# A change to a kernel

A Trainium2 kernel in raw Bass. Each change is traced through the code before it is run; then its result is given, and at the end why.

## The inputs

The reference program's inputs, by name, type and shape:

~~~text
x: float32 [1, 128, 256]
ctx_1024: float32 [1, 12544, 256]
L0_xattn_Wqkv: float32 [768, 256]
L0_xattn_Wout: float32 [256, 256]
L0_xattn_b_out: float32 [256]
L0_xattn_Wgate: float32 [256, 256]
L0_xattn_b_gate: float32 [256]
L0_xattn_gamma: float32 [256]
L0_xattn_beta: float32 [256]
L0_attn_wq: float32 [256, 256]
L0_attn_wk: float32 [256, 256]
L0_attn_wv: float32 [256, 256]
L0_attn_wo: float32 [256, 256]
L0_attn_gq: float32 [256]
L0_attn_gk: float32 [256]
L0_attn_gv: float32 [256]
L0_attn_go: float32 [256]
L0_ffn_w1: float32 [1024, 256]
L0_ffn_b1: float32 [1024]
L0_ffn_w2: float32 [256, 1024]
L0_ffn_b2: float32 [256]
~~~

## The kernel

This version passes the check below. Parts that the changes do not touch are left out, as marked.

~~~python
from contextlib import ExitStack
import numpy as np
import concourse.bass as bass
from concourse import mybir
F32 = mybir.dt.float32
F16 = mybir.dt.float16
BF16 = mybir.dt.bfloat16
ALU = mybir.AluOpType
ACT = mybir.ActivationFunctionType
AX_X = mybir.AxisListType.X
RMAX = bass.bass_isa.ReduceOp.max
P = 128
D = 256
C = D // P
H = 16
HD = D // H
PAIRS = H // 2
T = 12544 // P
# ... lines 19 to 22 left out
VW = 32
HID = 1024
HC = HID // P
RING = 4
X_SCALE = 16.0
W_SCALE = 32.0
S_SCALE = 16.0
LN_EPS = 1e-5
RMS_EPS = 1e-6
ROUND = 12582912.0
NEG = -1e30
M_SCALE = 256.0
# ... lines 35 to 51 stand in the diff
def halves_swapped(ap):
    return ap.rearrange("p (h u e) -> p h u e", u=2, e=8)[:, :, ::-1, :]
# ... lines 54 to 57 left out
def perceiver_block(nc, A, out):
    with ExitStack() as ctx:
        def sb(name, shape, dt=F32):
            return ctx.enter_context(nc.sbuf_tensor(name, shape, dt))
        def ps(name, shape, dt=F32):
            return ctx.enter_context(nc.psum_tensor(name, shape, dt))
        def sem(name):
            return ctx.enter_context(nc.semaphore(name))
# ... lines 66 to 80 left out
        vt = sb("vt", [P, RING, H, VW])
# ... lines 82 to 86 left out
        cols = sb("cols", [P, 2 * C + HC])
        rows = sb("rows", [P, 7, D])
        idf = sb("idf", [P, P])
        idh = sb("idh", [P, P], F16)
        idb = sb("idb", [P, P], BF16)
        masks = sb("masks", [P, 2 + 8 + P])
        hmask = masks[:, 0:2]
        hmask8 = masks[:, 2:10]
        causal = masks[:, 10:10 + P]
        mhalf = sb("mhalf", [P, 1])
        ones = sb("ones", [P, P])
        crow = sb("crow", [P, 3 * D])
        ck = sb("ck", [P, D])
        xs = sb("xs", [P, D])
        res = sb("res", [P, D])
        st = sb("st", [P, 6])
        smv = sb("smv", [P, 2])
        sva = sb("sva", [P, 1])
        srs = sb("srs", [P, 1])
        tT = sb("tT", [P, C, P])
        qr = sb("qr", [P, D])
        norms = sb("norms", [P, 3 * H])
        roots = sb("roots", [P, 3 * H])
        kbnd = sb("kbnd", [P, H])
        bnd = sb("bnd", [P, H])
        bmx = sb("bmx", [P, 2])
        nbias = sb("nbias", [P, 1])
        flag = sb("flag", [P, 1], mybir.dt.int32)
# ... lines 115 to 126 stand in the diff
        alpha1 = sb("alpha1", [P, HC])
        flat = ctx_sb[:, :, :].rearrange("p t c -> p (t c)")
        used = [0]
        def late(n):
            used[0] += n
            assert used[0] <= T * D
            return flat[:, used[0] - n:used[0]]
        wog = late(4 * D).rearrange("p (w c n) -> p w c n", w=2, c=C)
# ... lines 135 to 157 stand in the diff
        betab = late(C * P).rearrange("p (c n) -> p c n", c=C)
        sq = late(C * D).rearrange("p (c n) -> p c n", c=C)
        xq, qb, qc, qs, csq, qsq = [late(D) for _ in range(6)]
        qp = late(3 * P).bitcast(F16).rearrange("p (a w n) -> p a w n", a=PAIRS, w=3)
# ... lines 162 to 168 left out
        g_max, g_run, g_one = late(H), late(H), late(2)
        g_row = late(P // 2).bitcast(F16)
        psS = [ps(f"psS{i}", [P, 8 * P]) for i in range(2)]
        psO = ps("psO", [P, 4 * P])
# ... lines 173 to 181 stand in the diff
        stats_s, mv_s, va_s, rs_s = [sem(n) for n in ("stats_s", "mv_s", "va_s", "rs_s")]
        xn_s, xhi_s, xlo_s, xt_ps, xt_sb = [sem(n) for n in ("xn_s", "xhi_s", "xlo_s", "xt_ps", "xt_sb")]
        kv_ps, kb_s, v_s, kc_s, ks_s, kr_s = [sem(n) for n in ("kv_ps", "kb_s", "v_s", "kc_s", "ks_s", "kr_s")]
        khi_s, klo_s, kt_ps, kt_sb = [sem(n) for n in ("khi_s", "klo_s", "kt_ps", "kt_sb")]
        sc_ps = [sem(f"sc_ps{i}") for i in range(2)]
# ... lines 187 to 194 stand in the diff
        GDVE = "st pad mv va xn hi lo xT kb kc ks kr khi khi2 klo khat mx0 mx1 run".split()
        GPE = "xT kv kT sc".split()
# ... lines 197 to 220 left out
        def _(sp):
            cv = A["ctx"].rearrange("(t p) c -> p t c", p=P)
# ... lines 223 to 244 left out
            AHEAD = 5
            FULL = T // RING
# ... lines 247 to 249 left out
            def group_tables(i):
                for k in range(RING):
                    tables(i * RING + k, k)
# ... lines 253 to 255 left out
            for k in range(1, RING):
                sp.dma_start(qhat[0:96, k, :], qhat[0:96, 0, :]).then_inc(qh_in, 16)
            sp.wait_ge(dve_s, dve("flag"))
            with sp.If(sp.value_load(flag[0:1, 0:1]) > 0):
                exact_maximum()
            with sp.Fori(1, FULL - AHEAD) as i:
                tokens(i + AHEAD)
# ... lines 263 to 277 stand in the diff
        @block.gpsimd
        def _(g):
            g.memset(mhalf[:], -0.5)
            g.memset(vt[:].rearrange("p r h n -> p (r h n)"), 0.0).then_inc(pool_s, 1)
# ... lines 282 to 290 stand in the diff
                    rsqrt("x2_rs", "x2_va")
                if t == -4:
# ... lines 293 to 319 left out
            def exact_maximum():
                g.wait_ge(dve_s, dve("flag"))
                with g.If(g.value_load(flag[0:1, 0:1]) > 0):
                    with g.Fori(0, T) as t:
                        g.wait_ge(gdve_s, gdve(t, "va"))
# ... lines 325 to 332 stand in the diff
            a.dma_start(xs[:], A["x"][0]).then_inc(x_in, 16)
            a.dma_start(cols[:], A["cols"]).then_inc(cols_in, 16)
            a.dma_start(wkvq[:, :, 0:2 * D], A["wkvT"].rearrange("(c p) n -> p c n", p=P)).then_inc(wkv_in, 16)
            a.dma_start(wkvq[:, :, 2 * D:3 * D], A["wqT"].rearrange("(c p) n -> p c n", p=P)).then_inc(wq_in, 16)
            a.dma_start(idf[:], A["idf"]).then_inc(id_in, 16)
# ... lines 338 to 358 left out
            def slot(t, k, group):
# ... lines 360 to 374 left out
                if live(t + 2):
# ... lines 376 to 381 left out
                    a.activation(vt[:, r, :, 0:HD], psKV[:, D:2 * D].rearrange("p (h e) -> p h e", h=H), ACT.Copy,
                                 scale=1.0 / (X_SCALE * W_SCALE)).then_inc(v_s, 1)
                if live(t):
                    exps(t, k, 1)
            def exps(t, k, s):
# ... lines 387 to 389 left out
                if begun(t - 2):
                    a.wait_ge(pv_s[s], t - 1)
# ... lines 392 to 415 stand in the diff
                return te.matmul(o, l, r, start=start, stop=stop, **kw)
            def turn(name, dst, src, ident):
                for c in range(C):
                    ins = te.transpose(dst[:, c * P:(c + 1) * P], src[:, c * P:(c + 1) * P], ident)
                ins.then_inc(pe_s, 1)
# ... lines 421 to 431 left out
            def before(t):
# ... lines 433 to 441 left out
                if t == -1:
                    te.wait_ge(dve_s, dve("qlo"))
                    for p in range(PAIRS):
                        ins = te.transpose(psO[:, :].bitcast(F16)[0:96, p * P:(p + 1) * P], qp[:, p].rearrange("p w n -> p (w n)"), idh[:])
# ... lines 446 to 451 stand in the diff
                    with te.Fori(0, T) as t:
                        te.wait_ge(gdve_s, gdve(t, "lo"))
                        for j in range(4):
                            ins = te.transpose(psO[:, :].bitcast(F16)[:, j * P:(j + 1) * P], g_split[:, j // 2, (j % 2) * P:(j % 2 + 1) * P], idh[:])
# ... lines 456 to 539 left out
            def heads_back(name, src_ready):
                te.wait_ge(dve_s, dve(src_ready))
# ... lines 542 to 618 stand in the diff
        def _(v):
            def tt(o, x, y, op):
                return v.tensor_tensor(o, x, y, op)
            def ts(o, x, s1, s2, op0, op1=ALU.bypass):
                if s2 is None:
                    return v.tensor_scalar(o, x, s1, None, op0)
                return v.tensor_scalar(o, x, s1, s2, op0, op1)
            def magnitude(o, x):
                return v.scalar_tensor_tensor(out=o, in0=x, scalar=-1.0, in1=x, op0=ALU.mult, op1=ALU.max)
# ... lines 628 to 642 left out
            def before(t):
# ... lines 644 to 666 left out
                if t == -3:
# ... lines 668 to 672 left out
                    tt(qc.rearrange("p (h e) -> p h e", h=H), qb.rearrange("p (h e) -> p h e", h=H),
                       over_heads(rope[:, 0:1, 0:HD]), ALU.mult).then_inc(dve_s, 1)
                if t == -2:
# ... lines 676 to 682 stand in the diff
                    v.tensor_reduce(norms[:, H:2 * H], psS[1][:, 0:D].rearrange("p (h e) -> p h e", h=H), AX_X, ALU.add).then_inc(dve_s, 1)
                    v.wait_ge(act_s, act("csq"))
                    v.tensor_reduce(norms[:, 2 * H:3 * H], csq.rearrange("p (h e) -> p h e", h=H), AX_X, ALU.add).then_inc(dve_s, 1)
                    v.wait_ge(act_s, act("qsq"))
                    v.tensor_reduce(norms[:, 0:H], qsq.rearrange("p (h e) -> p h e", h=H), AX_X, ALU.add).then_inc(dve_s, 1)
                if t == -1:
# ... lines 689 to 699 left out
                    v.tensor_reduce(bmx[:, 0:1], bnd[:], AX_X, ALU.max).then_inc(dve_s, 1)
                if t == 0:
                    v.wait_ge(pool_s, pool("bmax"))
                    ts(nbias[:], bmx[:, 1:2], -HD ** -0.5, -1.0, ALU.mult, ALU.add).then_inc(dve_s, 1)
                    ts(flag[:], bmx[:, 1:2], SAFE * HD ** 0.5, None, ALU.is_gt).then_inc(dve_s, 1)
# ... lines 705 to 710 stand in the diff
                v.memset(g_q[MROW:MROW + 1, :], 0.0)
# ... lines 712 to 813 left out
            def weighted(tag_r, tag_a, dst):
                o4 = psS[0][:, 0:4 * P].rearrange("p (h n) -> p h n", h=H)
                v.reciprocal(rden[:], o4[:, :, HD]).then_inc(dve_s, 1)
                v.wait_ge(dve_s, dve(tag_r))
                tt(dst.rearrange("p (h e) -> p h e", h=H), o4[:, :, 0:HD],
                             rden[:].unsqueeze(2).to_broadcast([P, H, HD]), ALU.mult).then_inc(dve_s, 1)
# ... lines 820 to 978 stand in the diff
    dist = np.abs(pos[None, :] - pos[:, None])
    bias = (np.exp(-dist * f(0.1)) - dist * f(0.05)).astype(f)
    at = ((np.arange(T * P, dtype=f) + f(0.5)) * f(P / (T * P)) - f(0.5)).astype(f)
# ... lines 982 to 1003 left out
def kernel(**inputs):
    import concourse.bacc as bacc
    from concourse.bass_utils import run_bass_kernel_spmd
    I = {n: np.asarray(v) for n, v in inputs.items()}
    x3 = lambda n: I["L0_" + n]
# ... lines 1009 to 1015 left out
    arrays = {
# ... lines 1017 to 1022 left out
        "wog": np.stack([chunks(x3("xattn_Wout")), chunks(x3("xattn_Wgate"))], axis=1),
# ... lines 1024 to 1029 stand in the diff
        "idh": np.eye(P, dtype=np.float16),
        "masks": masks,
# ... lines 1032 to 1037 left out
    A = {n: nc.dram_tensor(f"in_{n}", v.shape, mybir.dt.from_np(v.dtype), kind="ExternalInput").ap() for n, v in arrays.items()}
# ... lines 1039 to 1042 left out
~~~

## The check

Each version is built for the chip and then run in the instruction-level simulator with its race detector on. The run must end, and the outputs must be finite and agree with the reference within bounds. A version can fail by a data race, a semaphore race, a deadlock, NaN or inf, wrong values, a read of memory that it has not written, or a refusal by the build. The simulator fills memory that was never written with NaN and refuses most reads of bytes that still belong to an earlier tile.

## Change 1, to the kernel above

~~~diff
--- before.py
+++ after.py
@@ -35,17 +35,18 @@
 SAFE = 36.0
 def steps(names):
     names = names.split()
+    assert len(names) == len(set(names))
     return lambda name: names.index(name) + 1
 DVE_STEPS = """ones x_st x_mv x_va res x2_st x2_mv x2_va betab wgkv wgq xq kvlo ck qb qc qr qlo nw nc nq
     qhat kbnd bnd bmax nbias flag
-    osb idb rden att attc attT ae aeT z e1 gate dd dg x1 l1_st l1_mv l1_va h
-    wab wabs ws ws2 wr wt0 wt1 wtern ab1 ab2 alpha1 alpha2
-    rva hn rn mx mxc rsc sc cod0 cod1 cod codT tw q3 qkT0 qbd0 qkT1 qbd1 vv0 vv
-    sm smx smd pT osb2 rden2 y yva yn yrn ymx ymxc yrsc ysc ycod0 ycod1 ycod ycodT ytw yo x2
-    l2_st l2_mv l2_va l2 l2T oa ob out"""
-ACT_STEPS = "kvhi wsq xqT crow csq qhi qsq roots ez sg1 sg2 hsq ex ysq ge"
-PE_STEPS = """crow xqT q bnd qT oT attT ae aeT z wsum alpha1 alpha2
-    codT q3 qkT0 qkT1 sc pT o2 oT2 ycodT yo l2T hid out"""
+    idb cmask wab0 wab1 al10 ws ws2 wt0 wt1 wtern al11 alpha1 al2 osb dg0 dg1 alpha2
+    rden att attc attT ae aeT dd xr z dg x1 l1_st l1_mv l1_va h hv rva u mx mxc rr sc cq ck3 cv codq codk codv tw0 tw
+    codkT q2lo klo kT qbT mx0 sub0 mx1 sub1 mx2 sub2 mx3 sub3 pT3 rden2 y yu ymx yva ymxc yrr ysc yc ycod ycodT ytw0 ytw x2
+    l2_st l2_mv l2_va l2 x2b l2lo l2T oa out"""
+ACT_STEPS = """kvhi wsq xqT crow csq qhi qsq roots sg1 sg2 sigt gate expt
+    codqT codvT q2hi khi vv qaT ex0 ex1 pT0 ex2 pT1 ex3 pT2 ysq gelt l2hi"""
+PE_STEPS = """crow xqT q bnd qT wsum alpha2 oT attT ae aeT z
+    codqT codkT q3 k3 codvT v3 qaT qbT kT sc0 sc1 sc2 sc3 pT0 pT1 pT2 pT3 o2 ycodT yo l2T out"""
 POOL_STEPS = "vt0 vt x_rs x2_rs qs bmax l1_rs h_rs y_rs l2_rs"
 PRODS = ((0, 0), (0, 1), (1, 0), (1, 1), (2, 0), (3, 0))
 FIRST, LOOP0, LOOP1, LAST = -6, 4, 92, T + 1
@@ -115,12 +116,17 @@
         rden = sb("rden", [P, H])
         junk = sb("junk", [P, D])
         sqs = sb("sqs", [P, 1])
+        rms = sb("rms", [P, 1])
+        hvar = sb("hvar", [P, 1])
         mx3 = sb("mx3", [P, 3])
         mc3 = sb("mc3", [P, 3])
         ri3 = sb("ri3", [P, 3])
         sc3 = sb("sc3", [P, 3])
         tw = sb("tw", [P, 3])
         smx = sb("smx", [P, H])
+        warm = sb("warm", [P, 1])
+        al2 = sb("al2", [P, C])
+        cmask = sb("cmask", [P, P], BF16)
         wabs = sb("wabs", [P, 4])
         wsc = sb("wsc", [P, 4])
         wsr = sb("wsr", [P, 4])
@@ -135,23 +141,28 @@
         wat = late(8 * D).rearrange("p (w c n) -> p w c n", w=4, c=C)
         w1 = late(C * HID).rearrange("p (c n) -> p c n", c=C)
         w2 = late(HC * D).rearrange("p (c n) -> p c n", c=HC)
+        w1n = late(HC * D).rearrange("p (n c) -> p n c", n=HC)
+        w2n = late(C * HID).rearrange("p (c n) -> p c n", c=C)
         LATE_TILES = used[0] // D
         watt = late(4 * D).bitcast(BF16).rearrange("p (w c n) -> p w c n", w=4, c=C)
-        big = late(H * P)
-        big2 = late(H * P)
-        qbd = late(2 * 8 * P).rearrange("p (c h q) -> p c h q", c=C, h=8)
-        qkT = late(4 * P).rearrange("p (c a q) -> p c a q", c=C, a=2)
+        w1s = late(C * HID // 2).bitcast(F16).rearrange("p (c n) -> p c n", c=C)
+        wround = late(H * P)
+        big, big2, bigT = w1n.rearrange("p n c -> p (n c)"), w2n.rearrange("p c n -> p (c n)"), wround
         hidT = late(HC * P).rearrange("p (c q) -> p c q", c=HC)
-        rn = late(3 * D).rearrange("p (w n) -> p w n", w=3)
+        u = late(3 * D).rearrange("p (w n) -> p w n", w=3)
         codes = late(3 * D).rearrange("p (w n) -> p w n", w=3)
         codeb = late(3 * P).bitcast(BF16).rearrange("p (w n) -> p w n", w=3)
-        codeT = late(3 * P).bitcast(BF16).rearrange("p (w c q) -> p w c q", w=3, c=C)
-        q3 = late(3 * D).rearrange("p (w n) -> p w n", w=3)
+        codeT = late(3 * P).bitcast(BF16).rearrange("p (w n) -> p w n", w=3)
+        qsp = late(2 * D).bitcast(F16).rearrange("p (s h u e) -> p s h u e", s=2, h=H, u=2)
+        ksp = late(D).bitcast(F16).rearrange("p (h u e) -> p h u e", h=H, u=2)
+        qT = late(2 * D).bitcast(F16).rearrange("p (s n) -> p s n", s=2)
+        kT = late(D).bitcast(F16)
         vv = late(H * VW).rearrange("p (h n) -> p h n", h=H)
+        l2s = late(D).bitcast(F16).rearrange("p (s n) -> p s n", s=2)
+        l2T = late(D).bitcast(F16).rearrange("p (s c q) -> p s c q", s=2, c=C)
+        diag = late(2 * P).rearrange("p (c q) -> p c q", c=C)
         osb = late(4 * P)
-        att, ae, ez, ae_z, x1, hb, alpha2 = [late(D) for _ in range(7)]
-        ab1 = big.rearrange("p (c n) -> p c n", c=C)
-        ab2 = big2.rearrange("p (c n) -> p c n", c=HC)
+        att, ae, gate, ae_z, x0, x1, hb, alpha2, x2b = [late(D) for _ in range(9)]
         EARLY_TILE = 64
         used[0] = EARLY_TILE * D
         wkvq = late(3 * C * D).rearrange("p (c n) -> p c n", c=C)
@@ -173,9 +184,12 @@
         psKV = ps("psKV", [P, 2 * D])
         psKT = ps("psKT", [P, 512])
         psXT = ps("psXT", [P, 512])
+        banks = [psS[0][:, 0:512], psS[0][:, 512:1024], psS[1][:, 0:512], psS[1][:, 512:1024]]
+        def hid_bank(n):
+            return (banks + [psO, psKT, psXT])[n % 7][:, 0:P]
         ktv = psKT[:, :].bitcast(F16)
         xtv = psXT[:, :].bitcast(F16)
-        ctx_in, rows_in, late_in = [sem(n) for n in ("ctx_in", "rows_in", "late_in")]
+        ctx_in, rows_in, att_in, ffn_in, nat_in = [sem(n) for n in ("ctx_in", "rows_in", "att_in", "ffn_in", "nat_in")]
         x_in, cols_in, wkv_in, wq_in, id_in, masks_in = [sem(n) for n in ("x_in", "cols_in", "wkv_in", "wq_in", "id_in", "masks_in")]
         rope0_in, rope_in, mrow_in, qh_in = [sem(n) for n in ("rope0_in", "rope_in", "mrow_in", "qh_in")]
         tab_in = [sem(f"tab_in{k}") for k in range(RING)]
@@ -187,8 +201,7 @@
         ex_s = [sem(f"ex_s{i}") for i in range(2)]
         pv_s = [sem(f"pv_s{i}") for i in range(2)]
         out_s = sem("out_s")
-        x1_s = sem("x1_s")
-        tw_s = sem("tw_s")
+        hid_s, ge_s = sem("hid_s"), sem("ge_s")
         dve_s, act_s, pe_s, pool_s = [sem(n) for n in ("dve_s", "act_s", "pe_s", "pool_s")]
         dve, act, pe, pool = steps(DVE_STEPS), steps(ACT_STEPS), steps(PE_STEPS), steps(POOL_STEPS)
         gin_s, gdve_s, gpe_s, gpool_s, grow_s = [sem(n) for n in ("gin_s", "gdve_s", "gpe_s", "gpool_s", "grow_s")]
@@ -263,15 +276,20 @@
                 group_tables(i)
             sp.wait_ge(ctx_in, 16 * FULL)
             sp.dma_start(ctx_sb[:, FULL * RING:T, :], cv[:, FULL * RING:T, :]).then_inc(ctx_in, 16)
-            with sp.Fori(FULL - AHEAD, FULL) as i:
-                group_tables(i)
+            sp.wait_ge(xn_s, LATE_TILES)
+            sp.dma_start(wat, A["wat"]).then_inc(att_in, 16)
+            group_tables(FULL - AHEAD)
+            sp.dma_start(w1n, A["w1"].rearrange("(n p) c -> p n c", p=P)).then_inc(nat_in, 16)
+            group_tables(FULL - AHEAD + 1)
+            sp.dma_start(w2n, A["w2"].rearrange("(c p) n -> p c n", p=P)).then_inc(nat_in, 16)
+            group_tables(FULL - AHEAD + 2)
+            sp.dma_start(wog, A["wog"]).then_inc(att_in, 16)
+            group_tables(FULL - AHEAD + 3)
+            sp.dma_start(w1, A["w1T"].rearrange("(c p) n -> p c n", p=P)).then_inc(ffn_in, 16)
+            group_tables(FULL - AHEAD + 4)
+            sp.dma_start(w2, A["w2T"].rearrange("(c p) n -> p c n", p=P)).then_inc(ffn_in, 16)
             for t in range(FULL * RING, T):
                 tables(t, t % RING)
-            sp.wait_ge(xn_s, LATE_TILES)
-            sp.dma_start(wog, A["wog"]).then_inc(late_in, 16)
-            sp.dma_start(wat, A["wat"]).then_inc(late_in, 16)
-            sp.dma_start(w1, A["w1T"].rearrange("(c p) n -> p c n", p=P)).then_inc(late_in, 16)
-            sp.dma_start(w2, A["w2T"].rearrange("(c p) n -> p c n", p=P)).then_inc(late_in, 16)
             sp.wait_ge(dve_s, dve("out"))
             sp.dma_start(out[0], xs[:]).then_inc(out_s, 16)
             sp.wait_ge(out_s, 16)
@@ -282,9 +300,9 @@
             g.wait_ge(pool_s, pool("vt0"))
             g.memset(vt[:, :, :, HD:HD + 1].rearrange("p r h n -> p r (h n)"), 1.0).then_inc(pool_s, 1)
             g.wait_ge(pool_s, pool("vt"))
-            def rsqrt(name, step):
+            def rsqrt(name, step, dst=srs, src=sva):
                 g.wait_ge(dve_s, dve(step))
-                g.tensor_tensor(srs[:], sva[:], mhalf[:], ALU.pow).then_inc(pool_s, 1)
+                g.tensor_tensor(dst[:], src[:], mhalf[:], ALU.pow).then_inc(pool_s, 1)
             rsqrt("x_rs", "x_va")
             def before(t):
                 if t == -5:
@@ -325,8 +343,8 @@
                         g.tensor_tensor(g_rs, g_va, mhalf[:], ALU.pow).then_inc(gpool_s, 1)
             slots(g, slot, before)
             rsqrt("l1_rs", "l1_va")
-            rsqrt("h_rs", "rva")
-            rsqrt("y_rs", "yva")
+            rsqrt("h_rs", "rva", rms, hvar)
+            rsqrt("y_rs", "yva", rms, hvar)
             rsqrt("l2_rs", "l2_va")
         @block.scalar
         def _(a):
@@ -392,24 +410,53 @@
                 a.activation(pr[:, k % 2, s, :], psS[s][:, :], ACT.Exp, bias=nbias[:],
                              scale=1.0 / (S_SCALE * S_SCALE)).then_inc(ex_s[s], 1)
             slots(a, slot, before)
+            a.wait_ge(ffn_in, 32)
+            a.activation(w1s, w1, ACT.Sign).then_inc(act_s, 1)
+            a.activation(w2, w2, ACT.Sign).then_inc(act_s, 1)
+            a.activation(warm[:], mhalf[:], ACT.Sigmoid).then_inc(act_s, 1)
             a.wait_ge(dve_s, dve("z"))
-            a.activation(ez, ae_z, ACT.Exp, scale=-1.0).then_inc(act_s, 1)
-            a.wait_ge(dve_s, dve("alpha2"))
-            a.wait_ge(pe_s, pe("alpha2"))
-            a.activation(w1, w1, ACT.Sign).then_inc(act_s, 1)
-            a.activation(w2, w2, ACT.Sign).then_inc(act_s, 1)
-            a.wait_ge(dve_s, dve("h"))
-            a.activation(junk[:], hb, ACT.Square, accum_out=sqs[:]).then_inc(act_s, 1)
-            a.wait_ge(dve_s, dve("smd"))
-            a.activation(big2, big, ACT.Exp, scale=HD ** -0.5).then_inc(act_s, 1)
+            a.activation(gate, ae_z, ACT.Sigmoid).then_inc(act_s, 1)
+            a.wait_ge(act_s, act("gate"))
+            a.activation(warm[:], mhalf[:], ACT.Exp).then_inc(act_s, 1)
+            a.wait_ge(pe_s, pe("codqT"))
+            a.activation(codeT[:, 0, :], psXT[:, :].bitcast(BF16)[:, 0:D], ACT.Copy).then_inc(act_s, 1)
+            a.wait_ge(pe_s, pe("codvT"))
+            a.activation(codeT[:, 2, :], psS[1][:, 4 * P:8 * P].bitcast(BF16)[:, 0:D], ACT.Copy).then_inc(act_s, 1)
+            def by_head(ap):
+                return ap.rearrange("p (h u e) -> p h u e", h=H, u=1)
+            a.wait_ge(dve_s, dve("tw"))
+            a.wait_ge(pe_s, pe("q3"))
+            a.activation(qsp[:, 0], by_head(psKV[:, 0:D]).to_broadcast([P, H, 2, HD]), ACT.Copy, scale=tw[:, 0:1]).then_inc(act_s, 1)
+            a.wait_ge(pe_s, pe("k3"))
+            a.activation(ksp[:, :, 0:1, :], by_head(psKT[:, 0:D]), ACT.Copy, scale=tw[:, 1:2]).then_inc(act_s, 1)
+            a.wait_ge(pe_s, pe("v3"))
+            a.activation(vv[:, :, 0:HD], psS[1][:, 0:D].rearrange("p (h e) -> p h e", h=H), ACT.Copy, scale=tw[:, 2:3]).then_inc(act_s, 1)
+            a.wait_ge(pe_s, pe("qaT"))
+            a.activation(qT[:, 0, :], psO[:, :].bitcast(F16)[:, 0:4 * P], ACT.Copy).then_inc(act_s, 1)
+            def quarter_exp(g):
+                a.wait_ge(dve_s, dve(f"sub{g}"))
+                a.activation(big2[:, 4 * g * P:4 * (g + 1) * P], big[:, 4 * g * P:4 * (g + 1) * P], ACT.Exp,
+                             scale=HD ** -0.5).then_inc(act_s, 1)
+            def quarter_out(g):
+                a.wait_ge(pe_s, pe(f"pT{g}"))
+                a.activation(bigT[:, 4 * g * P:4 * (g + 1) * P], (psO, psKV, psKT, psXT)[g][:, :], ACT.Copy).then_inc(act_s, 1)
+            quarter_exp(0)
+            quarter_exp(1)
+            quarter_out(0)
+            quarter_exp(2)
+            quarter_out(1)
+            quarter_exp(3)
+            quarter_out(2)
             a.wait_ge(dve_s, dve("y"))
             a.activation(junk[:], att, ACT.Square, accum_out=sqs[:]).then_inc(act_s, 1)
-            for c in range(HC):
-                if c == 0:
-                    a.wait_ge(pe_s, pe("hid"))
-                ins = a.activation(hidT[:, c, :], psS[0][:, c * P:(c + 1) * P], ACT.Gelu,
-                                   bias=cols[:, 2 * C + c:2 * C + c + 1], scale=alpha1[:, c:c + 1])
-            ins.then_inc(act_s, 1)
+            a.wait_ge(act_s, act("expt"))
+            a.activation(warm[:], mhalf[:], ACT.Gelu).then_inc(act_s, 1)
+            a.wait_ge(dve_s, dve("l2"))
+            a.activation(l2s[:, 0, :], hb, ACT.Copy).then_inc(act_s, 1)
+            for n in range(HC):
+                a.wait_ge(hid_s, n + 1)
+                a.activation(hidT[:, n, :], hid_bank(n), ACT.Gelu, bias=cols[:, 2 * C + n:2 * C + n + 1],
+                             scale=alpha1[:, n:n + 1]).then_inc(ge_s, 1)
         @block.tensor
         def _(te):
             def mm(o, l, r, start, stop, **kw):
@@ -446,6 +493,9 @@
                     ins.then_inc(pe_s, 1)
                 if t == 0:
                     exact_maximum()
+                if t == T - 1:
+                    te.wait_ge(dve_s, dve("wab1"))
+                    mm(psXT[:, 0:4], ones[:], wabs[:], True, True).then_inc(pe_s, 1)
             def exact_maximum():
                 te.wait_ge(dve_s, dve("flag"))
                 with te.If(te.value_load(flag[0:1, 0:1]) > 0):
@@ -542,77 +592,102 @@
                 for g in range(4):
                     ins = te.transpose(psS[0][:, g * P:(g + 1) * P], osb[:, g * P:(g + 1) * P], idf[:])
                 ins.then_inc(pe_s, 1)
+            te.wait_ge(dve_s, dve("ws"))
+            te.wait_ge(dve_s, dve("dg1"))
+            for c in range(C):
+                ins = mm(psXT[:, c * P:(c + 1) * P], ones[:], diag[:, c, :], True, True)
+            ins.then_inc(pe_s, 1)
             heads_back("oT", "osb")
-            te.wait_ge(late_in, 64)
+            te.wait_ge(att_in, 32)
             te.wait_ge(dve_s, dve("attc"))
             turn("attT", psXT, att, idf[:])
             product("ae", psKV[:, 0:D], tT, wog[:, 0], "attT")
             te.wait_ge(dve_s, dve("ae"))
             turn("aeT", psXT, ae, idf[:])
             product("z", psKV[:, 0:D], tT, wog[:, 1], "aeT")
-            te.wait_ge(dve_s, dve("wabs"))
-            mm(psKT[:, 0:4], ones[:], wabs[:], True, True).then_inc(pe_s, 1)
-            te.wait_ge(dve_s, dve("ab1"))
-            for n in range(HC):
+            def codes_turned(name, w, dst, ready):
+                te.wait_ge(dve_s, dve(ready))
                 for c in range(C):
-                    ins = mm(psS[1][:, n:n + 1], ab1[:, c, n * P:(n + 1) * P], ones[:, 0:1], c == 0, c == C - 1)
-            ins.then_inc(pe_s, 1)
-            te.wait_ge(dve_s, dve("ab2"))
-            for n in range(HC):
-                ins = mm(psKV[:, D:2 * D], ones[:], ab2[:, n, :], n == 0, n == HC - 1)
-            ins.then_inc(pe_s, 1)
-            te.wait_ge(dve_s, dve("cod"))
-            xtb = psXT[:, :].bitcast(BF16)
-            for w in range(3):
+                    ins = te.transpose(dst[:, :].bitcast(BF16)[:, c * P:(c + 1) * P], codeb[:, w, c * P:(c + 1) * P], idb[:])
+                ins.then_inc(pe_s, 1)
+            def projected(name, w, dst, weights):
                 for c in range(C):
-                    ins = te.transpose(xtb[:, (2 * w + c) * P:(2 * w + c + 1) * P], codeb[:, w, c * P:(c + 1) * P], idb[:])
-            ins.then_inc(pe_s, 1)
-            te.wait_ge(dve_s, dve("codT"))
-            for w in range(3):
-                for c in range(C):
-                    ins = mm(psS[0][:, w * D:(w + 1) * D], codeT[:, w, c, :], watt[:, w, c, :], c == 0, c == C - 1)
-            ins.then_inc(pe_s, 1)
-            te.wait_ge(dve_s, dve("q3"))
-            for c in range(C):
-                if c:
-                    te.wait_ge(dve_s, dve("qbd0"))
-                for w in range(2):
-                    ins = te.transpose(psXT[:, w * P:(w + 1) * P], q3[:, w, c * P:(c + 1) * P], idf[:])
+                    ins = mm(dst[:, 0:D], codeT[:, w, c * P:(c + 1) * P], watt[:, weights, c, :], c == 0, c == C - 1)
                 ins.then_inc(pe_s, 1)
-            te.wait_ge(dve_s, dve("qbd1"))
-            for h in range(H):
-                ins = mm(psS[h // 8][:, (h % 8) * P:(h % 8 + 1) * P], qbd[:, h // 8, h % 8, :], qkT[:, h // 8, 1, :], True, True)
-            ins.then_inc(pe_s, 1)
-            te.wait_ge(act_s, act("ex"))
-            for h in range(H):
-                ins = te.transpose(psS[h // 8][:, (h % 8) * P:(h % 8 + 1) * P], big2[:, h * P:(h + 1) * P], idf[:])
-            ins.then_inc(pe_s, 1)
-            te.wait_ge(dve_s, dve("pT"))
+            codes_turned("codqT", 0, psXT, "codq")
+            codes_turned("codkT", 1, psO, "codk")
+            te.wait_ge(act_s, act("codqT"))
+            projected("q3", 0, psKV, 0)
+            te.wait_ge(dve_s, dve("codkT"))
+            projected("k3", 1, psKT, 1)
+            codes_turned("codvT", 2, banks[3], "codv")
+            te.wait_ge(act_s, act("codvT"))
+            projected("v3", 2, banks[2], 2)
+            def parts_turned(name, dst, src):
+                for g in range(4):
+                    ins = te.transpose(dst[:, :].bitcast(F16)[:, g * P:(g + 1) * P], src.rearrange("p h u e -> p (h u e)")[:, g * P:(g + 1) * P], idh[:])
+                ins.then_inc(pe_s, 1)
+            te.wait_ge(act_s, act("q2hi"))
+            parts_turned("qaT", psO, qsp[:, 0])
+            te.wait_ge(dve_s, dve("q2lo"))
+            parts_turned("qbT", psKV, qsp[:, 1])
+            te.wait_ge(dve_s, dve("klo"))
+            parts_turned("kT", psXT, ksp)
+            te.wait_ge(act_s, act("vv"))
+            for g in range(4):
+                mm(banks[g].rearrange("p (h n) -> p h n", h=4), idb[:], cmask[:].unsqueeze(1).to_broadcast([P, 4, P]), True, False,
+                   skip_group_check=True)
+            te.wait_ge(dve_s, dve("kT"))
+            te.wait_ge(act_s, act("qaT"))
+            te.wait_ge(dve_s, dve("qbT"))
             for g in range(4):
                 for j in range(4):
-                    h = 4 * g + j
-                    ins = mm(psO[32 * j:32 * j + VW, g * P:(g + 1) * P], vv[:, h, :], big[:, h * P:(h + 1) * P], g == 0, True,
-                             skip_group_check=True)
+                    r = slice(32 * j, 32 * j + 32)
+                    for part in range(2):
+                        ins = mm(banks[g][:, j * P:(j + 1) * P], qT[r, part, g * P:(g + 1) * P], kT[r, g * P:(g + 1) * P], False,
+                                 part == 1, skip_group_check=True)
+                ins.then_inc(pe_s, 1)
+            def probs_turned(g):
+                te.wait_ge(act_s, act(f"ex{g}"))
+                for h in range(4 * g, 4 * g + 4):
+                    ins = te.transpose((psO, psKV, psKT, psXT)[g][:, (h % 4) * P:(h % 4 + 1) * P], big2[:, h * P:(h + 1) * P], idf[:])
+                ins.then_inc(pe_s, 1)
+            def values_and_sums(g):
+                for h in range(4 * g, 4 * g + 4):
+                    ins = mm(banks[0][:, h * VW:h * VW + HD + 1], bigT[:, h * P:(h + 1) * P], vv[:, h, 0:HD + 1], True, True)
+                return ins
+            probs_turned(0)
+            probs_turned(1)
+            te.wait_ge(act_s, act("pT0"))
+            values_and_sums(0)
+            probs_turned(2)
+            te.wait_ge(act_s, act("pT1"))
+            values_and_sums(1)
+            probs_turned(3)
+            te.wait_ge(act_s, act("pT2"))
+            values_and_sums(2)
+            te.wait_ge(dve_s, dve("pT3"))
+            values_and_sums(3).then_inc(pe_s, 1)
+            codes_turned("ycodT", 0, psXT, "ycod")
+            te.wait_ge(dve_s, dve("ycodT"))
+            projected("yo", 0, psKV, 3)
+            te.wait_ge(act_s, act("l2hi"))
+            te.wait_ge(dve_s, dve("l2lo"))
+            for p in range(2):
+                for c in range(C):
+                    ins = te.transpose(xtv[:, (2 * p + c) * P:(2 * p + c + 1) * P], l2s[:, p, c * P:(c + 1) * P], idh[:])
             ins.then_inc(pe_s, 1)
-            heads_back("oT2", "osb2")
-            te.wait_ge(dve_s, dve("ycod"))
-            for c in range(C):
-                ins = te.transpose(xtb[:, c * P:(c + 1) * P], codeb[:, 0, c * P:(c + 1) * P], idb[:])
-            ins.then_inc(pe_s, 1)
-            te.wait_ge(dve_s, dve("ycodT"))
-            for c in range(C):
-                ins = mm(psKV[:, 0:D], codeT[:, 0, c, :], watt[:, 3, c, :], c == 0, c == C - 1)
-            ins.then_inc(pe_s, 1)
-            te.wait_ge(dve_s, dve("l2"))
-            turn("l2T", psXT, hb, idf[:])
             te.wait_ge(dve_s, dve("l2T"))
             te.wait_ge(act_s, act("sg2"))
             for n in range(HC):
+                if n >= 7:
+                    te.wait_ge(ge_s, n - 6)
                 for c in range(C):
-                    ins = mm(psS[0][:, n * P:(n + 1) * P], w1[:, c, n * P:(n + 1) * P], tT[:, c, :], c == 0, c == C - 1)
-            ins.then_inc(pe_s, 1)
-            te.wait_ge(act_s, act("ge"))
+                    for p in range(2):
+                        ins = mm(hid_bank(n), w1s[:, c, n * P:(n + 1) * P], l2T[:, p, c, :], c + p == 0, c + p == 2)
+                ins.then_inc(hid_s, 1)
             for n in range(HC):
+                te.wait_ge(ge_s, n + 1)
                 ins = mm(psKV[:, 0:D], hidT[:, n, :], w2[:, n, :], n == 0, n == HC - 1)
             ins.then_inc(pe_s, 1)
         @block.vector
@@ -676,7 +751,7 @@
                     v.wait_ge(dve_s, dve("qc"))
                     v.wait_ge(pool_s, pool("qs"))
                     tt(qr[:], qc, qs, ALU.add).then_inc(dve_s, 1)
-                    v.wait_ge(act_s, act("qhi"))
+                    v.wait_ge(act_s, act("q2hi"))
                     v.scalar_tensor_tensor(out=qp[:, :, 2, :], in0=by_pair(qr[:]), scalar=S_SCALE * HD ** -0.5, in1=qp[:, :, 0, :],
                                            op0=ALU.mult, op1=ALU.subtract).then_inc(dve_s, 1)
                     v.wait_ge(pe_s, pe("bnd"))
@@ -705,6 +780,40 @@
                     v.wait_ge(dve_s, dve("flag"))
                     with v.If(v.value_load(flag[0:1, 0:1]) > 0):
                         exact_maximum()
+                if t == 93:
+                    v.tensor_copy(idb[:], idf[:]).then_inc(dve_s, 1)
+                    v.tensor_copy(cmask[:], causal).then_inc(dve_s, 1)
+                    v.memset(vv[:, :, HD:HD + 1], 1.0)
+                    v.memset(qsp[:, 1, :, 1:2, :], 0.0)
+                if t == 94:
+                    v.wait_ge(att_in, 32)
+                    mean_parts(0)
+                if t == 95:
+                    mean_parts(2)
+                if t == 96:
+                    v.wait_ge(nat_in, 32)
+                    v.tensor_reduce(alpha1[:, 0:HC // 2], w1n[:, 0:HC // 2, :], AX_X, ALU.add, apply_absolute_value=True).then_inc(dve_s, 1)
+                if t == 98:
+                    v.wait_ge(pe_s, pe("wsum"))
+                    ts(wsc[:], psXT[:, 0:4], 1.0 / (D * D), 1e-5, ALU.mult, ALU.max).then_inc(dve_s, 1)
+                    v.wait_ge(dve_s, dve("ws"))
+                    v.reciprocal(wsr[:], wsc[:]).then_inc(dve_s, 1)
+                    v.wait_ge(dve_s, dve("ws2"))
+                    for w in range(4):
+                        ins = ts(wround[:, w * C * D:(w + 1) * C * D], wat[:, w].rearrange("p c n -> p (c n)"), wsr[:, w:w + 1], 1.0,
+                                 ALU.mult, ALU.min)
+                    ins.then_inc(dve_s, 1)
+                    v.wait_ge(dve_s, dve("wt0"))
+                    ts(wround, wround, -1.0, ROUND, ALU.max, ALU.add).then_inc(dve_s, 1)
+                    v.wait_ge(dve_s, dve("wt1"))
+                    ts(watt.rearrange("p w c n -> p (w c n)"), wround, -ROUND, None, ALU.add).then_inc(dve_s, 1)
+                    v.tensor_reduce(alpha1[:, HC // 2:HC], w1n[:, HC // 2:HC, :], AX_X, ALU.add, apply_absolute_value=True).then_inc(dve_s, 1)
+                    v.wait_ge(dve_s, dve("al11"))
+                    ts(alpha1[:], alpha1[:], 1.0 / D, None, ALU.mult).then_inc(dve_s, 1)
+                    v.tensor_reduce(al2[:], w2n, AX_X, ALU.add, apply_absolute_value=True).then_inc(dve_s, 1)
+            def mean_parts(w):
+                v.tensor_reduce(wabs[:, w:w + 2], wat[:, w:w + 2].rearrange("p w c n -> p w (c n)"), AX_X, ALU.add,
+                                apply_absolute_value=True).then_inc(dve_s, 1)
             def exact_maximum():
                 v.wait_ge(rope_in, 16)
                 v.memset(g_k[MROW:MROW + 1, :], M_SCALE)
@@ -820,159 +929,111 @@
                 v.wait_ge(dve_s, dve(tag_a))
             v.wait_ge(pv_s[1], T)
             v.tensor_copy(osb, psO[:, :]).then_inc(dve_s, 1)
-            v.wait_ge(dve_s, dve("osb"))
-            v.tensor_copy(idb[:], idf[:]).then_inc(dve_s, 1)
-            v.wait_ge(dve_s, dve("idb"))
+            v.wait_ge(dve_s, dve("al2"))
+            for c in range(C):
+                ts(diag[:, c, :], idf[:], al2[:, c:c + 1], 1.0 / HID, ALU.mult, ALU.mult).then_inc(dve_s, 1)
+            v.wait_ge(pe_s, pe("alpha2"))
+            v.tensor_copy(alpha2, psXT[:, 0:D]).then_inc(dve_s, 1)
             v.wait_ge(pe_s, pe("oT"))
             weighted("rden", "att", att)
             tt(att, att, crow[:, D:2 * D], ALU.add).then_inc(dve_s, 1)
-            v.wait_ge(dve_s, dve("attc"))
             v.wait_ge(pe_s, pe("attT"))
             v.tensor_copy(tT[:].rearrange("p c q -> p (c q)"), psXT[:, 0:D]).then_inc(dve_s, 1)
-            v.wait_ge(dve_s, dve("attT"))
             v.wait_ge(rows_in, 16)
             v.wait_ge(pe_s, pe("ae"))
             tt(ae, psKV[:, 0:D], rows[:, 0, :], ALU.add).then_inc(dve_s, 1)
-            v.wait_ge(dve_s, dve("ae"))
             v.wait_ge(pe_s, pe("aeT"))
             v.tensor_copy(tT[:].rearrange("p c q -> p (c q)"), psXT[:, 0:D]).then_inc(dve_s, 1)
-            v.wait_ge(dve_s, dve("aeT"))
+            tt(ae, ae, res[:], ALU.subtract).then_inc(dve_s, 1)
+            v.tensor_tensor(x0, xs[:], res[:], ALU.add).then_inc(dve_s, 1)
             v.wait_ge(pe_s, pe("z"))
             tt(ae_z, psKV[:, 0:D], rows[:, 1, :], ALU.add).then_inc(dve_s, 1)
-            v.wait_ge(dve_s, dve("z"))
-            v.wait_ge(act_s, act("ez"))
-            ts(ez, ez, 1.0, None, ALU.add).then_inc(dve_s, 1)
-            v.wait_ge(dve_s, dve("e1"))
-            v.reciprocal(ez, ez).then_inc(dve_s, 1)
-            v.wait_ge(dve_s, dve("gate"))
-            tt(ae, ae, res[:], ALU.subtract).then_inc(dve_s, 1)
-            v.wait_ge(dve_s, dve("dd"))
-            tt(ae, ae, ez, ALU.mult).then_inc(dve_s, 1)
+            v.wait_ge(act_s, act("gate"))
+            v.wait_ge(dve_s, dve("xr"))
+            tt(ae, ae, gate, ALU.mult).then_inc(dve_s, 1)
             v.wait_ge(dve_s, dve("dg"))
-            v.tensor_tensor(x1, xs[:], res[:], ALU.add).then_inc(x1_s, 1)
-            v.wait_ge(x1_s, 1)
-            tt(x1, x1, ae, ALU.add).then_inc(dve_s, 1)
+            tt(x1, x0, ae, ALU.add).then_inc(dve_s, 1)
             v.wait_ge(dve_s, dve("x1"))
             norm("l1", x1)
             centred("h", hb, x1, "l1_rs")
-            magnitude(big, wat.rearrange("p w c n -> p (w c n)")).then_inc(dve_s, 1)
-            v.wait_ge(dve_s, dve("wab"))
-            v.tensor_reduce(wabs[:], big.rearrange("p (w n) -> p w n", w=4), AX_X, ALU.add).then_inc(dve_s, 1)
-            v.wait_ge(dve_s, dve("wabs"))
-            v.wait_ge(pe_s, pe("wsum"))
-            ts(wsc[:], psKT[:, 0:4], 1.0 / (D * D), 1e-5, ALU.mult, ALU.max).then_inc(dve_s, 1)
-            v.wait_ge(dve_s, dve("ws"))
-            v.reciprocal(wsr[:], wsc[:]).then_inc(dve_s, 1)
-            v.wait_ge(dve_s, dve("ws2"))
-            tt(big.rearrange("p (w n) -> p w n", w=4), wat.rearrange("p w c n -> p w (c n)"),
-                        wsr[:].unsqueeze(2).to_broadcast([P, 4, 2 * D]), ALU.mult).then_inc(dve_s, 1)
-            v.wait_ge(dve_s, dve("wr"))
-            ts(big, big, 1.0, -1.0, ALU.min, ALU.max).then_inc(dve_s, 1)
-            v.wait_ge(dve_s, dve("wt0"))
-            ts(big, big, ROUND, None, ALU.add).then_inc(dve_s, 1)
-            v.wait_ge(dve_s, dve("wt1"))
-            ts(watt.rearrange("p w c n -> p (w c n)"), big, -ROUND, None, ALU.add).then_inc(dve_s, 1)
-            v.wait_ge(dve_s, dve("wtern"))
-            magnitude(ab1.rearrange("p c n -> p (c n)"), w1.rearrange("p c n -> p (c n)")).then_inc(dve_s, 1)
-            v.wait_ge(dve_s, dve("ab1"))
-            magnitude(ab2.rearrange("p c n -> p (c n)"), w2.rearrange("p c n -> p (c n)")).then_inc(dve_s, 1)
-            v.wait_ge(dve_s, dve("ab2"))
-            v.wait_ge(pe_s, pe("alpha1"))
-            ts(alpha1[:], psS[1][:, 0:HC], 1.0 / D, None, ALU.mult).then_inc(dve_s, 1)
-            v.wait_ge(dve_s, dve("alpha1"))
-            v.wait_ge(pe_s, pe("alpha2"))
-            ts(alpha2, psKV[:, D:2 * D], 1.0 / HID, None, ALU.mult).then_inc(dve_s, 1)
-            v.wait_ge(dve_s, dve("alpha2"))
-            def quantised(tag, n, gains, rms_ready):
-                v.wait_ge(act_s, act(rms_ready))
-                ts(sva[:], sqs[:], 1.0 / D, RMS_EPS, ALU.mult, ALU.add).then_inc(dve_s, 1)
-                v.wait_ge(dve_s, dve({"": "rva", "y": "yva"}[tag]))
-                v.wait_ge(pool_s, pool({"": "h_rs", "y": "y_rs"}[tag]))
-                src = hb if tag == "" else att
-                ts(junk[:], src[:], srs[:], None, ALU.mult).then_inc(dve_s, 1)
-                v.wait_ge(dve_s, dve(tag + ("hn" if tag == "" else "n")))
-                r = rn[:, 0:n, :]
-                tt(r, junk[:].unsqueeze(1).to_broadcast([P, n, D]), gains, ALU.mult).then_inc(dve_s, 1)
-                v.wait_ge(dve_s, dve(tag + "rn"))
-                v.tensor_reduce(mx3[:, 0:n], r, AX_X, ALU.max, apply_absolute_value=True).then_inc(dve_s, 1)
+            v.scalar_tensor_tensor(out=hvar[:], in0=smv[:, 1:2], scalar=srs[:], in1=srs[:], op0=ALU.mult, op1=ALU.mult).then_inc(dve_s, 1)
+            v.wait_ge(dve_s, dve("hv"))
+            ts(hvar[:], hvar[:], RMS_EPS, None, ALU.add).then_inc(dve_s, 1)
+            v.wait_ge(dve_s, dve("rva"))
+            def gained(tag, n, src, gains):
+                tt(u[:, 0:n, :], src.unsqueeze(1).to_broadcast([P, n, D]), gains, ALU.mult).then_inc(dve_s, 1)
+                v.wait_ge(dve_s, dve(tag + "u"))
+                v.tensor_reduce(mx3[:, 0:n], u[:, 0:n, :], AX_X, ALU.max, apply_absolute_value=True).then_inc(dve_s, 1)
+            def code_scales(tag, n, root):
+                v.wait_ge(pool_s, pool(root))
                 v.wait_ge(dve_s, dve(tag + "mx"))
-                ts(mc3[:, 0:n], mx3[:, 0:n], 1e-5, None, ALU.max).then_inc(dve_s, 1)
+                ts(mc3[:, 0:n], mx3[:, 0:n], rms[:], 1e-5, ALU.mult, ALU.max).then_inc(dve_s, 1)
                 v.wait_ge(dve_s, dve(tag + "mxc"))
                 v.reciprocal(ri3[:, 0:n], mc3[:, 0:n]).then_inc(dve_s, 1)
-                v.wait_ge(dve_s, dve(tag + "rsc"))
-                ts(sc3[:, 0:n], ri3[:, 0:n], 127.0, None, ALU.mult).then_inc(dve_s, 1)
+                v.wait_ge(dve_s, dve(tag + "rr"))
+                ts(sc3[:, 0:n], ri3[:, 0:n], rms[:], 127.0, ALU.mult, ALU.mult).then_inc(dve_s, 1)
                 v.wait_ge(dve_s, dve(tag + "sc"))
-                cd = codes[:, 0:n, :]
-                tt(cd, r, sc3[:, 0:n].unsqueeze(2).to_broadcast([P, n, D]), ALU.mult).then_inc(dve_s, 1)
-                v.wait_ge(dve_s, dve(tag + "cod0"))
-                ts(cd, cd, ROUND, None, ALU.add).then_inc(dve_s, 1)
-                v.wait_ge(dve_s, dve(tag + "cod1"))
-                ts(codeb[:, 0:n, :], cd, -ROUND, None, ALU.add).then_inc(dve_s, 1)
-                v.wait_ge(dve_s, dve(tag + "cod"))
-                v.wait_ge(pe_s, pe(tag + "codT"))
-                v.tensor_copy(codeT[:, 0:n].rearrange("p w c q -> p (w c q)"), psXT[:, :].bitcast(BF16)[:, 0:n * D]).then_inc(dve_s, 1)
-                v.wait_ge(dve_s, dve(tag + "codT"))
-            quantised("", 3, rows[:, 3:6, :], "hsq")
-            v.tensor_tensor(tw[:], mc3[:], wsc[:, 0:3], ALU.mult).then_inc(tw_s, 1)
-            v.wait_ge(tw_s, 1)
-            ts(tw[:], tw[:], 1.0 / 127, None, ALU.mult).then_inc(dve_s, 1)
+            gained("", 3, hb, rows[:, 3:6, :])
+            code_scales("", 3, "h_rs")
+            for w in range(3):
+                ts(codes[:, w, :], u[:, w, :], sc3[:, w:w + 1], ROUND, ALU.mult, ALU.add).then_inc(dve_s, 1)
+            for w in range(3):
+                v.wait_ge(dve_s, dve(("cq", "ck3", "cv")[w]))
+                ts(codeb[:, w, :], codes[:, w, :], -ROUND, None, ALU.add).then_inc(dve_s, 1)
+            ts(tw[:], mc3[:], 1.0 / 127, None, ALU.mult).then_inc(dve_s, 1)
+            v.wait_ge(dve_s, dve("tw0"))
+            v.tensor_tensor(tw[:], tw[:], wsc[:, 0:3], ALU.mult).then_inc(dve_s, 1)
+            v.wait_ge(pe_s, pe("codkT"))
+            v.tensor_copy(codeT[:, 1, :], psO[:, :].bitcast(BF16)[:, 0:D]).then_inc(dve_s, 1)
             v.wait_ge(dve_s, dve("tw"))
-            v.wait_ge(pe_s, pe("q3"))
-            tt(q3, psS[0][:, 0:3 * D].rearrange("p (w n) -> p w n", w=3), tw[:].unsqueeze(2).to_broadcast([P, 3, D]), ALU.mult).then_inc(dve_s, 1)
-            v.wait_ge(dve_s, dve("q3"))
-            for c in range(C):
-                v.wait_ge(pe_s, pe(f"qkT{c}"))
-                v.tensor_copy(qkT[:, c].rearrange("p a q -> p (a q)"), psXT[:, 0:2 * P]).then_inc(dve_s, 1)
-                v.wait_ge(dve_s, dve(f"qkT{c}"))
-                tt(qbd[:, c], qkT[:, c, 0:1, :].to_broadcast([P, 8, P]), hmask8.unsqueeze(2).to_broadcast([P, 8, P]), ALU.mult).then_inc(dve_s, 1)
-                v.wait_ge(dve_s, dve(f"qbd{c}"))
-            v.tensor_copy(vv, vt[:, 0]).then_inc(dve_s, 1)
-            v.wait_ge(dve_s, dve("vv0"))
-            v.tensor_copy(vv[:, :, 0:HD], q3[:, 2, :].rearrange("p (h e) -> p h e", h=H)).then_inc(dve_s, 1)
-            v.wait_ge(dve_s, dve("vv"))
-            v.wait_ge(pe_s, pe("sc"))
-            bh = big.rearrange("p (h q) -> p h q", h=H)
-            for s in range(2):
-                ins = tt(bh[:, 8 * s:8 * s + 8, :], psS[s][:, :].rearrange("p (h q) -> p h q", h=8),
-                         causal.unsqueeze(1).to_broadcast([P, 8, P]), ALU.add)
-            ins.then_inc(dve_s, 1)
-            v.wait_ge(dve_s, dve("sm"))
-            v.tensor_reduce(smx[:], bh, AX_X, ALU.max).then_inc(dve_s, 1)
-            v.wait_ge(dve_s, dve("smx"))
-            tt(bh, bh, smx[:].unsqueeze(2).to_broadcast([P, H, P]), ALU.subtract).then_inc(dve_s, 1)
-            v.wait_ge(dve_s, dve("smd"))
-            v.wait_ge(pe_s, pe("pT"))
-            for s in range(2):
-                ins = v.tensor_copy(big[:, s * 8 * P:(s + 1) * 8 * P], psS[s][:, :])
-            ins.then_inc(dve_s, 1)
-            v.wait_ge(dve_s, dve("pT"))
+            v.wait_ge(act_s, act("q2hi"))
+            v.scalar_tensor_tensor(out=qsp[:, 1, :, 0:1, :], in0=psKV[:, 0:D].rearrange("p (h u e) -> p h u e", h=H, u=1),
+                                   scalar=tw[:, 0:1], in1=qsp[:, 0, :, 0:1, :], op0=ALU.mult, op1=ALU.subtract).then_inc(dve_s, 1)
+            v.wait_ge(act_s, act("khi"))
+            v.scalar_tensor_tensor(out=ksp[:, :, 1:2, :], in0=psKT[:, 0:D].rearrange("p (h u e) -> p h u e", h=H, u=1),
+                                   scalar=tw[:, 1:2], in1=ksp[:, :, 0:1, :], op0=ALU.mult, op1=ALU.subtract).then_inc(dve_s, 1)
+            v.wait_ge(pe_s, pe("kT"))
+            v.tensor_copy(kT, xtv[:, 0:4 * P]).then_inc(dve_s, 1)
+            v.tensor_copy(qT[:, 1, :], psKV[:, :].bitcast(F16)[:, 0:4 * P]).then_inc(dve_s, 1)
+            for g in range(4):
+                v.wait_ge(pe_s, pe(f"sc{g}"))
+                sg = banks[g].rearrange("p (h n) -> p h n", h=4)
+                m = smx[:, 4 * g:4 * g + 4]
+                v.tensor_reduce(m, sg, AX_X, ALU.max).then_inc(dve_s, 1)
+                v.wait_ge(dve_s, dve(f"mx{g}"))
+                tt(big[:, 4 * g * P:4 * (g + 1) * P].rearrange("p (h n) -> p h n", h=4), sg, m.unsqueeze(2).to_broadcast([P, 4, P]),
+                   ALU.subtract).then_inc(dve_s, 1)
+            v.wait_ge(pe_s, pe("pT3"))
+            v.tensor_copy(bigT[:, 12 * P:16 * P], psXT[:, :]).then_inc(dve_s, 1)
             v.wait_ge(pe_s, pe("o2"))
-            v.tensor_copy(osb, psO[:, :]).then_inc(dve_s, 1)
-            v.wait_ge(dve_s, dve("osb2"))
-            v.wait_ge(pe_s, pe("oT2"))
             weighted("rden2", "y", att)
-            quantised("y", 1, rows[:, 6:7, :], "ysq")
-            v.tensor_tensor(tw[:, 0:1], mc3[:, 0:1], wsc[:, 3:4], ALU.mult).then_inc(tw_s, 1)
-            v.wait_ge(tw_s, 2)
-            ts(tw[:, 0:1], tw[:, 0:1], 1.0 / 127, None, ALU.mult).then_inc(dve_s, 1)
+            gained("y", 1, att, rows[:, 6:7, :])
+            v.wait_ge(act_s, act("ysq"))
+            ts(hvar[:], sqs[:], 1.0 / D, RMS_EPS, ALU.mult, ALU.add).then_inc(dve_s, 1)
+            code_scales("y", 1, "y_rs")
+            ts(codes[:, 0, :], u[:, 0, :], sc3[:, 0:1], ROUND, ALU.mult, ALU.add).then_inc(dve_s, 1)
+            v.wait_ge(dve_s, dve("yc"))
+            ts(codeb[:, 0, :], codes[:, 0, :], -ROUND, None, ALU.add).then_inc(dve_s, 1)
+            v.wait_ge(pe_s, pe("ycodT"))
+            v.tensor_copy(codeT[:, 0, :], psXT[:, :].bitcast(BF16)[:, 0:D]).then_inc(dve_s, 1)
+            ts(tw[:, 0:1], mc3[:, 0:1], 1.0 / 127, None, ALU.mult).then_inc(dve_s, 1)
+            v.wait_ge(dve_s, dve("ytw0"))
+            v.tensor_tensor(tw[:, 0:1], tw[:, 0:1], wsc[:, 3:4], ALU.mult).then_inc(dve_s, 1)
             v.wait_ge(dve_s, dve("ytw"))
             v.wait_ge(pe_s, pe("yo"))
-            ts(junk[:], psKV[:, 0:D], tw[:, 0:1], None, ALU.mult).then_inc(dve_s, 1)
-            v.wait_ge(dve_s, dve("yo"))
-            tt(x1, x1, junk[:], ALU.add).then_inc(dve_s, 1)
+            v.scalar_tensor_tensor(out=x1, in0=psKV[:, 0:D], scalar=tw[:, 0:1], in1=x1, op0=ALU.mult, op1=ALU.add).then_inc(dve_s, 1)
             v.wait_ge(dve_s, dve("x2"))
             norm("l2", x1)
             centred("l2", hb, x1, "l2_rs")
+            tt(x2b, x1, rows[:, 2, :], ALU.add).then_inc(dve_s, 1)
+            v.wait_ge(act_s, act("l2hi"))
+            tt(l2s[:, 1, :], hb, l2s[:, 0, :], ALU.subtract).then_inc(dve_s, 1)
             v.wait_ge(pe_s, pe("l2T"))
-            v.tensor_copy(tT[:].rearrange("p c q -> p (c q)"), psXT[:, 0:D]).then_inc(dve_s, 1)
-            v.wait_ge(dve_s, dve("l2T"))
+            v.tensor_copy(l2T.rearrange("p s c q -> p (s c q)"), xtv[:, 0:4 * P]).then_inc(dve_s, 1)
             v.wait_ge(pe_s, pe("out"))
             tt(junk[:], psKV[:, 0:D], alpha2, ALU.mult).then_inc(dve_s, 1)
             v.wait_ge(dve_s, dve("oa"))
-            tt(junk[:], junk[:], rows[:, 2, :], ALU.add).then_inc(dve_s, 1)
-            v.wait_ge(dve_s, dve("ob"))
-            tt(xs[:], junk[:], x1, ALU.add).then_inc(dve_s, 1)
-            v.wait_ge(dve_s, dve("out"))
+            tt(xs[:], junk[:], x2b, ALU.add).then_inc(dve_s, 1)
 def bias_factors():
     f = np.float32
     pos = np.arange(P, dtype=f)
@@ -1024,6 +1085,8 @@
         "wat": np.stack([chunks(x3("attn_w" + n)) for n in "qkvo"], axis=1),
         "w1T": x3("ffn_w1").T,
         "w2T": x3("ffn_w2").T,
+        "w1": x3("ffn_w1"),
+        "w2": x3("ffn_w2"),
         "cols": np.concatenate([x3("xattn_gamma").reshape(C, P), x3("xattn_beta").reshape(C, P), x3("ffn_b1").reshape(HC, P)]).T,
         "rows": np.concatenate([x3("xattn_b_out"), x3("xattn_b_gate"), x3("ffn_b2")] + [x3("attn_g" + n) for n in "qkvo"]),
         "idf": np.eye(P, dtype=np.float32),
~~~

### Trace

1. Hunks in order.
- Step tables: new DVE_STEPS, ACT_STEPS and PE_STEPS, plus a uniqueness assert.
- SBUF: `rms`, `hvar`, `warm`, `al2`, `cmask` are added. The late region gains `w1n`, `w2n`, `w1s`, `wround`, `qsp`, `ksp`, `qT`, `kT`, `l2s`, `diag` and others. `big` and `big2` become views of `w1n` and `w2n`.
- PSUM: `banks` names the four halves of psS, and `hid_bank` cycles seven banks.
- Semaphores: `late_in` becomes `att_in`, `ffn_in`, `nat_in`; `x1_s` and `tw_s` become `hid_s` and `ge_s`.
- SP: weight loads are interleaved with the last five table groups.
- Pool: `rsqrt` takes destination and source.
- Scalar tail: new sigmoid, code copies, q/k/v scaling, quarter exps, per-chunk Gelu.
- Tensor: a weight sum at t = T-1, and a rewritten tail.
- Vector: one wait at t == -2 renamed, work added at t = 93 to 98, and a rewritten tail.
- Host: `w1` and `w2` arrays are added.

2. Step tables. Do names repeat inside one list? ACT_STEPS reads `kvhi wsq xqT crow csq qhi qsq roots sg1 sg2 sigt gate expt codqT codvT q2hi khi vv qaT ex0 ex1 pT0 ex2 pT1 ex3 pT2 ysq gelt l2hi`. `qhi` and `q2hi` are separate names, so the assert accepts them. Positions: kvhi 1, wsq 2, xqT 3, crow 4, csq 5, qhi 6, qsq 7, roots 8, sg1 9, sg2 10, sigt 11, gate 12, expt 13, codqT 14, codvT 15, q2hi 16. In DVE_STEPS, qc is 16, qr 17, qlo 18, nw 19, nc 20, nq 21. Both `act("qhi")` = 6 and `act("q2hi")` = 16 resolve without an error.

3. Does the late region fit? `late` asserts `used[0] <= T * D`, which is 98 * 256 = 25088 floats. The declarations in that region are all printed, and the total is 95 * D = 24320, so it fits. `big` spans H*P = 2048 floats and `w1n` spans HC*D = 2048; `w2n` spans C*HID = 2048. The views match in size.

4. SP. `att_in` receives two increments of 16, from wat and wog; `ffn_in` two; `nat_in` two. `te.wait_ge(att_in, 32)`, `a.wait_ge(ffn_in, 32)` and `v.wait_ge(nat_in, 32)` all ask for the full total, and a full total means all the data of both DMAs has landed. The five `group_tables` calls cover FULL-5 to FULL-1, the same trips as the removed loop.

5. SP's new ordering: `sp.wait_ge(xn_s, LATE_TILES)` now stands before the last table groups. LATE_TILES is computed after `w2n`, so it covers the DMA targets wog, wat, w1, w2, w1n and w2n. It needs vector progress through those tiles, and T - 5*RING = 98 - 20 = 78 or so tiles have tables by then. Whether the count stays below that turns on omitted declarations, so it is left open.

6. Vector at t == -2. The changed line is `v.wait_ge(act_s, act("q2hi"))`, standing between the increment for `qr` and the one for `qlo`. The instruction it guards reads `qp[:, :, 0, :]`, the high part of the query, and writes `qp[:, :, 2, :]`. The step it previously named was `qhi`, still at position 6. Its new value is 16. Can act_s reach 16 while the vector queue stands here?

7. Follow the scalar queue. Its prefix provides at most the steps before the tail: kvhi to roots, 8 increments. The printed tail begins after `slots(a, slot, before)`:
   - `a.wait_ge(ffn_in, 32)`, then sg1 and sg2, giving 10;
   - the warm Sigmoid, giving 11;
   - `a.wait_ge(dve_s, dve("z"))`, before gate, which would be 12.

   So even if every omitted wait in the scalar prologue and the slots were free, act_s stops at 11. Steps 12 to 16 lie behind `dve("z")`.

8. Where is dve z produced? `tt(ae_z, psKV[:, 0:D], rows[:, 1, :], ALU.add).then_inc(dve_s, 1)` is in the vector tail, after all slots. The vector queue runs in program order, and its t == -2 block comes before slot 0. With the vector stopped after `qr`, dve_s is 17, while z is past the thirties. The scalar engine needs z before it can produce q2hi, and the vector needs q2hi before it can go on to z. That is a closed cycle.

9. Could any other increment of `act_s` fill the count? The printed `act_s` increments are the scalar tail's, all in that same queue. The omitted scalar prologue must supply exactly the eight early names for the tail's indices to hold. The other engines use `dve_s`, `pe_s` and `pool_s`. In addition, the tensor queue at t == -1 waits for `dve("qlo")` = 18, which is never reached, so qhat and the scores are never made. The real standstill therefore comes earlier than act_s = 11. SP also waits for `dve("flag")`, so it stops as well, and `ffn_in` is never fed.

10. Can the block at t == -2 be skipped? FIRST = -6, and `before` handles -3, -2, -1 and 0 explicitly; `qlo` must be counted for later steps such as `flag`. The block is on the path in every run.

11. Remaining places, briefly.
   - `ts(hvar[:], sqs[:], ...)` follows `act("ysq")`, so its source is written.
   - `cmask` is written at t = 93 from `causal`, and the mask matmuls wait for `act("vv")`, which is later than step `cmask` through the code chain.
   - Each mask matmul has start true over one 512-column bank, and the score matmuls then accumulate with start false on bits set by it. As the Trainium skill's PSUM page states, those add onto the written columns.
   - In the hidden product, `c + p == 0` starts and `c + p == 2` stops, over (0,0), (0,1), (1,0), (1,1): one start and one stop.
   - `hid_bank(7)` reuses bank 0 after `te.wait_ge(ge_s, 1)`, since n - 6 = 1.
   - `x0`, `gate` and `al2` are written before being read.

   None of these is reached in execution.

12. Weighing. The wait on `act("q2hi")` in the vector prologue asks for 16 on a semaphore that cannot pass 11 until the vector itself has gone on. This holds on every schedule, and no omitted line can lift the count without breaking the step numbering. The LATE_TILES margin is only an open question. The forecast is that the vector, scalar, tensor and SP queues stand still during the prologue and the run never ends.

Verdict before the run: it deadlocks (chance of passing: 2 in 100).

### Result

The version deadlocked.

~~~text
DeadlockException: Deadlock detected!
simulate(): machine quiescent with 39 timeline(s) still parked — deadlock:
  core 0 I-2038: parked on SemWait { wait: SyncWait { sync_type: semaphore, id: 148, ant_name: Some("act_s"), wait_mode: sem_ge_imm, wait_value: Some(16), wait_reg: None }, receive_overhead_ns: 7 }
  core 0 I-329: parked on SemWait { wait: SyncWait { sync_type: semaphore, id: 121, ant_name: Some("va_s"), wait_mode: sem_ge_imm, wait_value: Some(5), wait_reg: None }, receive_overhead_ns: 8 }
  core 0 I-516: parked on SemWait { wait: SyncWait { sync_type: semaphore, id: 147, ant_name: Some("dve_s"), wait_mode: sem_ge_imm, wait_value: Some(21), wait_reg: None }, receive_overhead_ns: 8 }
[cut]
~~~

## Why change 1 failed

Another version passed the same check. Against the failing version:

~~~diff
--- before.py
+++ after.py
@@ -640,21 +640,22 @@
             te.wait_ge(dve_s, dve("kT"))
             te.wait_ge(act_s, act("qaT"))
             te.wait_ge(dve_s, dve("qbT"))
-            for g in range(4):
-                for j in range(4):
-                    r = slice(32 * j, 32 * j + 32)
+            for j in range(4):
+                r = slice(32 * j, 32 * j + 32)
+                for g in range(4):
                     for part in range(2):
-                        ins = mm(banks[g][:, j * P:(j + 1) * P], qT[r, part, g * P:(g + 1) * P], kT[r, g * P:(g + 1) * P], False,
+                        ins = mm(banks[j][:, g * P:(g + 1) * P], qT[r, part, g * P:(g + 1) * P], kT[r, g * P:(g + 1) * P], False,
                                  part == 1, skip_group_check=True)
                 ins.then_inc(pe_s, 1)
-            def probs_turned(g):
-                te.wait_ge(act_s, act(f"ex{g}"))
-                for h in range(4 * g, 4 * g + 4):
-                    ins = te.transpose((psO, psKV, psKT, psXT)[g][:, (h % 4) * P:(h % 4 + 1) * P], big2[:, h * P:(h + 1) * P], idf[:])
+            def probs_turned(j):
+                te.wait_ge(act_s, act(f"ex{j}"))
+                for g in range(4):
+                    ins = te.transpose((psO, psKV, psKT, psXT)[j][:, g * P:(g + 1) * P], big2[:, (4 * j + g) * P:(4 * j + g + 1) * P], idf[:])
                 ins.then_inc(pe_s, 1)
-            def values_and_sums(g):
-                for h in range(4 * g, 4 * g + 4):
-                    ins = mm(banks[0][:, h * VW:h * VW + HD + 1], bigT[:, h * P:(h + 1) * P], vv[:, h, 0:HD + 1], True, True)
+            def values_and_sums(j):
+                for g in range(4):
+                    h = 4 * g + j
+                    ins = mm(banks[0][:, h * VW:h * VW + HD + 1], bigT[:, (4 * j + g) * P:(4 * j + g + 1) * P], vv[:, h, 0:HD + 1], True, True)
                 return ins
             probs_turned(0)
             probs_turned(1)
@@ -751,7 +752,7 @@
                     v.wait_ge(dve_s, dve("qc"))
                     v.wait_ge(pool_s, pool("qs"))
                     tt(qr[:], qc, qs, ALU.add).then_inc(dve_s, 1)
-                    v.wait_ge(act_s, act("q2hi"))
+                    v.wait_ge(act_s, act("qhi"))
                     v.scalar_tensor_tensor(out=qp[:, :, 2, :], in0=by_pair(qr[:]), scalar=S_SCALE * HD ** -0.5, in1=qp[:, :, 0, :],
                                            op0=ALU.mult, op1=ALU.subtract).then_inc(dve_s, 1)
                     v.wait_ge(pe_s, pe("bnd"))
~~~

`I-2038` is parked on `act_s` for 16. In ACT_STEPS `q2hi` is step 16 and `qhi` step 6, and the vector prologue at `t == -2` says `v.wait_ge(act_s, act("q2hi"))` before it writes `qp[:, :, 2, :]`. The scalar queue reaches `q2hi` only after `a.wait_ge(dve_s, dve("z"))`, with z = 53 in DVE_STEPS. The vector queue stands after `qr`, so `dve_s` is 17. Scalar needs vector's tail and vector needs scalar's tail: a cycle on every schedule.

The parked wait on `dve_s` for 21 is the step `nq`, three increments behind `qlo` = 18; the wait on `va_s` is likely downstream too.

The rule comes from the code and the message: counted increments on one in-order queue. The repair's `v.wait_ge(act_s, act("qhi"))` removes the cause and still covers the read of `qp[:, :, 0, :]`; the kernel before the change carried that wait. A chip would hang too, since the same semaphores never reach their counts.

The repair's other hunk gives each 32-row group its own bank, `banks[j]`. It does not bear on this deadlock.

The trace in hindsight. Steps 6 to 8 decided it; the message's 16 confirms the count. Step 5 is false twice. "78 or so tiles" should be 76: (FULL - AHEAD) * RING = 19 * 4. "turns on omitted declarations" is also wrong: `wog` is 4 tiles and `wat`, `w1`, `w2`, `w1n`, `w2n` are 8 each, all printed, so LATE_TILES = 44, below 76. Step 11 passed over a hazard: the failing loop sends row groups 32j, j = 0 to 3, into one `banks[g]`, and the Trainium skill's PSUM page says different row tiles in one bank collide; this was not run, and the passing version no longer has it. Step 9 leaned on the left-out scalar prologue for its eight increments.

To carry over. When a step-name table is rewritten and a name such as `qhi` gains a near twin, check every wait that uses either name: its position in the table must be reachable before the waiting queue's own next increments are needed.
